# A change to a kernel

A Trainium2 kernel in raw Bass. Each change is traced through the code before it is run; then its result is given, and at the end why.

## The inputs

From the reference program:

~~~python
kernel_name = 'mk_gnn_ffn_d1_gnn_r32_94fe14'
~~~

The reference program's inputs, by name, type and shape:

~~~text
x: float32 [625, 512]
src: int32 [20000]
dst: int32 [20000]
L0_gnn_W: float32 [512, 512]
L0_gnn_b_w: float32 [512]
L0_gnn_a: float32 [1024]
L0_gnn_b_a: float32 []
L0_ffn_Wr: float32 [512, 8]
L0_ffn_br: float32 [8]
L0_ffn_W1: float32 [8, 512, 512]
L0_ffn_b1: float32 [8, 512]
L0_ffn_W2: float32 [8, 512, 512]
L0_ffn_b2: float32 [8, 512]
~~~

## The kernel

This version passes the check below. Parts that the changes do not touch are left out, as marked.

~~~python
from contextlib import ExitStack
import concourse.bass as bass
from concourse import mybir
F32 = mybir.dt.float32
BF16 = mybir.dt.bfloat16
I32 = mybir.dt.int32
U32 = mybir.dt.uint32
ALU = mybir.AluOpType
ACT = mybir.ActivationFunctionType
AX_X = mybir.AxisListType.X
N = 625
D = 512
E = 20000
NE = 8
NB = 5
BP = N // NB
KB = D // 128
EPS = 1e-5
SLOPE = 0.2
MAX_W = 3e38
MIN_DEN = 1e-38
CH = 128
NCH = -(-E // CH)
TAIL = E - (NCH - 1) * CH
STEP = N * CH // E
WIN = 24
BEFORE = 10
GN = 100
GC = GN // STEP
NG = -(-N // GN)
NP = NG * GN
GW = GN * NB
WC = WIN * NB
BAT = 5
NBAT = -(-NCH // BAT)
RB = 16
RING = RB * BAT
OHW = CH + WC
CAP = 128
ROUNDS = -(-N // CAP)
ROW = D + 5
GATE, TOK, MEAN, VAR, RSTD = D, D + 1, D + 2, D + 3, D + 4
HH = D // 2 + 1
FAR = 65536.0
BASE = 4096.0
NO_TOKEN = 1 << 20
WBUF = 4
def gnn_ffn(nc, x, src, dst, w_gnn, b_w, a, b_a, w_r, b_r, w1, b1, w2, b2, out):
    ctx = ExitStack()
    with ctx:
        def sb(name, shape, dt=F32):
            return ctx.enter_context(nc.sbuf_tensor(name, shape, dt))
        def sem(name):
            return ctx.enter_context(nc.semaphore(name))
        rows = sb("rows", [BP, NB, ROW])
        xn = sb("xn", [BP, NB, D])
        xnT = sb("xnT", [128, KB, N])
        hx = sb("hx", [BP, NB, D + 3])
        wexp_xsT = sb("wexp_xsT", [128, NB * NP])
        wexp = wexp_xsT[0:BP, :].rearrange("p (k n) -> p k n", k=NB)
        wt_fill = sb("wt_fill", [128, NB * NP])
        fill = wt_fill[:, 0:ROW]
        wt = wt_fill[0:BP, :].rearrange("p (k n) -> p k n", k=NB)
        e2_diag = sb("e2_diag", [BP, 2 * N])
        e2 = e2_diag[:, :].rearrange("p (s n) -> p s n", s=2)
        diag = e2_diag[:, 0:N].rearrange("p (k n) -> p k n", k=NB)
        wg = sb("wg", [128, KB, D + 2])
        a_bc = sb("a_bc", [128, 2, D])
        bw_bc = sb("bw_bc", [128, D + 2])
        ba_bc = sb("ba_bc", [128, 1])
# ... lines 71 to 84 left out
        edge_i = sb("edge_i", [128, 2, 2, CH], I32)
        edge_f = sb("edge_f", [128, 2, 2, CH])
        key_f = sb("key_f", [128, 2, 2, CH])
        hi_f = sb("hi_f", [128, 2, CH])
        keyT = sb("keyT", [128, 2, NCH])
# ... lines 90 to 98 left out
        ones_f = sb("ones_f", [128, 128])
        ones_b = sb("ones_b", [128, 128], BF16)
        zeros_b = sb("zeros_b", [128, 512], BF16)
        ident = sb("ident", [128, 128])
# ... lines 103 to 105 left out
        stats = sb("stats", [BP, 2, 6])
        mv = sb("mv", [BP, NB, 2])
        rstd1 = sb("rstd1", [BP, NB])
        vare = sb("vare", [BP, NB])
        minus_half = sb("minus_half", [BP, 1])
        junk = wexp_xsT[:, 0:D]
        s_low = sb("s_low", [BP, NB])
        minus_wr = sb("minus_wr", [BP, NE])
        den = sb("den", [BP, 2, 2])
        first_slot = sb("first_slot", [BP, NE])
        raw = sb("raw", [BP, NB, NE])
        lg = sb("lg", [BP, NB, NE])
        mx = sb("mx", [BP, NB])
# ... lines 119 to 128 left out
        slot_i = sb("slot_i", [BP, NB], I32)
        novr = sb("novr", [BP, 1])
        xs_dram = nc.dram_tensor("xs_dram", [NE * CAP, ROW], F32, kind="Internal").ap()
        pb = [ctx.enter_context(nc.psum_tensor(f"pb{i}", [128, 512], F32)) for i in range(8)]
        turn_bank = [pb[6], pb[7]]
        key_bank = pb[5]
        bad_sum = pb[4][0:1, 0:1]
        b1_ps = pb[4][:, 0:NE * KB]
        wr_ps = pb[4][0:BP, 64:64 + NE]
        h_bank = [(pb[0], pb[1]), (pb[2], pb[3])]
        sdst_bank = pb[6]
        sdst_last = pb[7][:, 0:BP]
        count_bank = [pb[4], pb[5], pb[0], pb[1], pb[2], pb[3], pb[4]]
# ... lines 142 to 146 left out
        xsT_bank = [pb[1], pb[2]]
        l1_bank = [(pb[3], pb[4]), (pb[5], pb[6])]
        l2_bank = [pb[7], pb[0]]
        x_loaded = [sem(f"x_loaded{b}") for b in range(NB)]
        edges_loaded = sem("edges_loaded")
        edges_padded = sem("edges_padded")
        wg_loaded = sem("wg_loaded")
        a_loaded = sem("a_loaded")
        small_loaded = sem("small_loaded")
        b2_loaded = sem("b2_loaded")
        w_loaded = [sem(f"w_loaded{e}") for e in range(NE)]
        fill_made = sem("fill_made")
        fill_stored = sem("fill_stored")
        pool_chain = sem("pool_chain")
        consts_made = sem("consts_made")
        dve_chain = sem("dve_chain")
        keys_made = sem("keys_made")
        keys_turned = sem("keys_turned")
        keys_copied = sem("keys_copied")
        bad_made = sem("bad_made")
        bad_summed = sem("bad_summed")
# ... lines 168 to 170 left out
        rstd_ready = sem("rstd_ready")
        xn_turned = sem("xn_turned")
        xnT_ready = sem("xnT_ready")
        sdst_done = sem("sdst_done")
        diag_ready = sem("diag_ready")
        s_low_ready = sem("s_low_ready")
        bw_ready = sem("bw_ready")
        wa_ready = sem("wa_ready")
        minus_wr_ready = sem("minus_wr_ready")
        wr_summed = sem("wr_summed")
        x2_ready = sem("x2_ready")
        shift_ready = sem("shift_ready")
        logits_done = sem("logits_done")
# ... lines 184 to 188 left out
        h_done = sem("h_done")
        h_copied = sem("h_copied")
# ... lines 191 to 223 left out
        out_written = sem("out_written")
        block = ctx.enter_context(nc.Block())
        def rows_of(t, b, w=D):
            return t[b * BP:(b + 1) * BP, 0:w]
        @block.sync
        def _(sp):
            sp.wait_ge(edges_padded, 2)
            ef = NCH - 1 - 128
            for s, t in enumerate((src, dst)):
                sp.dma_start(edge_i[:, s, 0, :], t[0:128 * CH].rearrange("(p c) -> p c", c=CH)).then_inc(edges_loaded, 16)
                sp.dma_start(edge_i[0:ef, s, 1, :],
                             t[128 * CH:(NCH - 1) * CH].rearrange("(p c) -> p c", c=CH)).then_inc(edges_loaded, 16)
                sp.dma_start(edge_i[ef:ef + 1, s, 1, 0:TAIL], t[(NCH - 1) * CH:E].unsqueeze(0)).then_inc(edges_loaded, 16)
            for b in range(NB):
                sp.dma_start(rows[:, b, 0:D], rows_of(x, b)).then_inc(x_loaded[b], 16)
            sp.dma_start(wg[:, :, 0:D], w_gnn.rearrange("(k p) n -> p k n", p=128)).then_inc(wg_loaded, 16)
            def load_weights(r, e):
                n = r * NE + e
                if not (isinstance(n, int) and n < WBUF):
                    sp.wait_ge(l2_done, n - WBUF + 1)
                sp.dma_start(w1_sb[:, e % WBUF, :, :],
                             w1[e].rearrange("(k p) f -> p k f", p=128)).then_inc(w_loaded[e], 16)
                sp.dma_start(w2_sb[:, e % WBUF, :, :],
                             w2[e].rearrange("(k p) f -> p k f", p=128)).then_inc(w_loaded[e], 16)
            def load_slots(r):
                sp.wait_ge(rows_scattered, (r + 1) * (16 * NB))
                for e in range(NE):
                    sp.dma_start(xs[:, e, :], xs_dram[e * CAP:(e + 1) * CAP, :]).then_inc(xs_loaded[e], 16)
            for e in range(WBUF):
                load_weights(0, e)
            sp.wait_ge(wt_done, NG)
            sp.dma_start(b2_bc, b2.partition_broadcast(128)).then_inc(b2_loaded, 16)
            load_slots(0)
            for e in range(WBUF, NE):
                load_weights(0, e)
            sp.wait_ge(over_flag, 1)
            more = sp.value_load(flags[0:1, 1:2])
            with sp.If(more != 0):
                with sp.Fori(1, ROUNDS) as r:
                    for e in range(WBUF):
                        load_weights(r, e)
                    sp.wait_ge(out_written, r * (16 * NE))
                    load_slots(r)
                    for e in range(WBUF, NE):
                        load_weights(r, e)
        @block.gpsimd
        def _(pool):
            chain = [0]
            def link(ins):
                chain[0] += 1
                ins.then_inc(pool_chain, 1)
                pool.wait_ge(pool_chain, chain[0])
            nc.gpsimd.memset(edge_i[:, 0, 1, :], -1).then_inc(edges_padded, 1)
            nc.gpsimd.memset(edge_i[:, 1, 1, :], N - 1).then_inc(edges_padded, 1)
            nc.gpsimd.memset(ones_f[:, :], 1.0)
            link(nc.gpsimd.memset(ident[:, :], 0.0))
            nc.gpsimd.affine_select(out=ident[:, :], in_=ident[:, :], compare_op=ALU.not_equal, fill=1.0,
                                    base=0, pattern=[[-1, 128]], channel_multiplier=1).then_inc(consts_made, 1)
            nc.gpsimd.iota(iota_b[:, :], pattern=[[1, CH]], base=0, channel_multiplier=0,
                           allow_small_or_imprecise_dtypes=True)
            nc.gpsimd.iota(shift[:, :], pattern=[[STEP * NB, NCH]], base=-BEFORE * NB, channel_multiplier=0,
                           allow_small_or_imprecise_dtypes=True).then_inc(consts_made, 1)
            def inv_std(b, which, var, to):
                pool.wait_ge(var_ready, which * NB + b + 1)
                link(nc.gpsimd.tensor_scalar(vare[:, b:b + 1], var, EPS, None, ALU.add))
                nc.gpsimd.tensor_tensor(to, vare[:, b:b + 1], minus_half[:, :], ALU.pow).then_inc(rstd_ready, 1)
            link(nc.gpsimd.memset(minus_half[:, :], -0.5))
            for b in range(NB):
                inv_std(b, 0, mv[:, b, 1:2], rstd1[:, b:b + 1])
            nc.gpsimd.memset(zeros_b[:, :], 0.0)
            nc.gpsimd.memset(ones_b[:, :], 1.0).then_inc(consts_made, 1)
            nc.gpsimd.memset(wexp[:, :, N:NP], 0.0)
            nc.gpsimd.memset(hx[:, :, D + 2:D + 3], 1.0).then_inc(consts_made, 1)
            nc.gpsimd.memset(fill[:, :], 0.0).then_inc(pool_chain, 1)
            chain[0] += 1
            pool.wait_ge(pool_chain, chain[0])
            nc.gpsimd.memset(fill[:, TOK:TOK + 1].bitcast(I32), NO_TOKEN).then_inc(fill_made, 1)
            nc.gpsimd.iota(rows[:, :, TOK:TOK + 1].bitcast(I32), pattern=[[BP, NB], [0, 1]], base=0, channel_multiplier=1)
            nc.gpsimd.iota(first_slot[:, :], pattern=[[CAP, NE]], base=-int(BASE), channel_multiplier=0,
# ... lines 303 to 335 left out
            scatter_out(0)
            pool.wait_ge(out_written, 16 * NE)
            pool.wait_ge(over_flag, 1)
            more = pool.value_load(flags[0:1, 1:2])
            with pool.If(more != 0):
                with pool.Fori(1, ROUNDS) as r:
                    for b in range(NB):
                        scatter_rows(r, b)
                    scatter_out(r)
                    pool.wait_ge(out_written, r * (16 * NE) + 16 * NE)
                nc.gpsimd.engine_nop()
        @block.scalar
        def _(act):
            act.dma_start(a_bc[:, :, :], a.rearrange("(t n) -> t n", t=2).partition_broadcast(128)).then_inc(a_loaded, 16)
            act.dma_start(bw_bc[:, 0:D], b_w.partition_broadcast(128)).then_inc(a_loaded, 16)
            act.dma_start(ba_bc[:, :], b_a.partition_broadcast(128)).then_inc(a_loaded, 16)
            act.dma_start(wr_sb[:, :, :], w_r.rearrange("(k p) n -> p k n", p=128)).then_inc(small_loaded, 16)
            act.dma_start(br_bc[:, :], b_r.partition_broadcast(BP)).then_inc(small_loaded, 16)
            act.dma_start(b1_row[:, :], b1.rearrange("e (k p) -> (e k) p", p=128)).then_inc(small_loaded, 16)
            act.wait_ge(keys_turned, 1)
            nc.scalar.copy(keyT[:, :, :], key_bank[:, 0:2 * NCH].rearrange("p (s c) -> p s c", s=2)).then_inc(keys_copied, 1)
            for b in range(NB):
                act.wait_ge(xn_turned, b + 1)
                nc.scalar.copy(xnT[:, :, b * BP:(b + 1) * BP],
                               turn_bank[b % 2][:, 0:KB * BP].rearrange("p (k n) -> p k n", k=KB)).then_inc(xnT_ready, 1)
            act.wait_ge(b1_turned, 1)
            nc.scalar.copy(b1T[:, :], b1_ps).then_inc(b1T_ready, 1)
            act.wait_ge(fill_made, 1)
            act.dma_start(xs_dram.rearrange("(e p) r -> p e r", p=CAP),
                          fill[:, :].unsqueeze(1).to_broadcast([128, NE, ROW])).then_inc(fill_stored, 16)
            for k in range(NB):
                act.wait_ge(h_done, k + 1)
                for t in range(2):
                    last = nc.scalar.copy(hx[:, k, t * HH:(t + 1) * HH], h_bank[k % 2][t][0:BP, 0:HH])
                last.then_inc(h_copied, 1)
            act.wait_ge(sdst_done, 1)
            n0 = 4 * BP
            for k in range(NB):
                act.wait_ge(s_low_ready, k + 1)
                nc.scalar.activation(wexp[:, k, 0:n0], sdst_bank[0:BP, 0:n0], ACT.Exp, bias=hx[:, k, D + 1:D + 2])
                nc.scalar.activation(wexp[:, k, n0:N], sdst_last[0:BP, :], ACT.Exp,
                                     bias=hx[:, k, D + 1:D + 2]).then_inc(exp_done, 1)
                if k >= 2:
                    act.wait_ge(wexp_ready, k - 1)
                nc.scalar.activation(e2[:, k % 2, 0:n0], sdst_bank[0:BP, 0:n0], ACT.Exp,
                                     bias=s_low[:, k:k + 1], scale=SLOPE)
                nc.scalar.activation(e2[:, k % 2, n0:N], sdst_last[0:BP, :], ACT.Exp,
                                     bias=s_low[:, k:k + 1], scale=SLOPE).then_inc(exp_done, 1)
            def copy_x2T(b):
                act.wait_ge(xn2_turned, b + 1)
                nc.scalar.copy(xnT[:, :, b * BP:(b + 1) * BP],
                               turn2_bank[b % 2][:, 0:KB * BP].rearrange("p (k n) -> p k n", k=KB)).then_inc(xn2T_ready, 1)
            def gate(b):
                act.wait_ge(shift_ready, b + 1)
                nc.scalar.activation(gate_e[:, b, :], shifted[:, b, :], ACT.Exp,
                                     accum_out=gsum[:, b:b + 1]).then_inc(gates_exp, 1)
            for b in range(NB):
                copy_x2T(b)
                gate(b)
            def round_act(r):
                for e in range(NE):
                    def n(back=0):
                        return r * NE + e + 1 - back
                    act.wait_ge(xs_turned, n())
                    if not (isinstance(r, int) and e < 2):
                        act.wait_ge(l1_done, n(2))
                    nc.scalar.copy(xsT[:, e % 2, :, :],
                                   xsT_bank[e % 2][:, :].rearrange("p (k n) -> p k n", k=KB)).then_inc(xsT_ready, 1)
                    if e >= 1:
                        relu(r, e - 1)
                relu(r, NE - 1)
            def relu(r, e):
                act.wait_ge(l1_half, r * NE + e + 1)
                if not (isinstance(r, int) and e < 2):
                    act.wait_ge(l2_done, r * NE + e - 1)
                for f in range(2):
                    last = nc.scalar.activation(h1T[:, e % 2, f, :], l1_bank[e % 2][0][:, f * CAP:(f + 1) * CAP], ACT.Relu,
                                                bias=b1T[:, e * KB + f:e * KB + f + 1])
                last.then_inc(relu_act, 1)
            round_act(0)
            act.wait_ge(over_flag, 1)
            more = act.value_load(flags[0:1, 1:2])
            with act.If(more != 0):
# ... lines 419 to 421 left out
        def _(dve):
            chain = [0]
            def link(ins):
                chain[0] += 1
                ins.then_inc(dve_chain, 1)
                dve.wait_ge(dve_chain, chain[0])
            dve.wait_ge(edges_loaded, 6 * 16)
            link(nc.vector.tensor_copy(edge_f[:, :, :, :], edge_i[:, :, :, :]))
            srcf, dstf = edge_f[:, 0, :, :], edge_f[:, 1, :, :]
            link(nc.vector.tensor_scalar(hi_f[:, :, :], srcf, float(BP), None, ALU.is_ge))
            for k in range(2, NB):
                link(nc.vector.scalar_tensor_tensor(hi_f[:, :, :], srcf, float(BP * k), hi_f[:, :, :], ALU.is_ge, ALU.add))
            nc.vector.scalar_tensor_tensor(key_f[:, 0, :, :], hi_f[:, :, :], -float(BP), srcf, ALU.mult, ALU.add)
            nc.vector.scalar_tensor_tensor(key_f[:, 1, :, :], dstf, float(NB), hi_f[:, :, :], ALU.mult,
                                           ALU.add).then_inc(keys_made, 1)
            def dot_a(row, t, to):
                link(nc.vector.tensor_tensor_reduce(out=junk[:, :], in0=row, in1=a_bc[:, t, :], scale=1.0, scalar=0.0,
                                                    op0=ALU.mult, op1=ALU.add, accum_out=to))
            def normalise_block(b):
                dve.wait_ge(rstd_ready, b + 1)
                nc.vector.tensor_scalar(xn[:, b, :], rows[:, b, 0:D], mv[:, b, 0:1], rstd1[:, b:b + 1], ALU.subtract,
                                        ALU.mult).then_inc(xn_ready, 1)
            for b in range(NB):
                dve.wait_ge(x_loaded[b], 16)
                link(nc.vector.bn_stats(stats[:, b % 2, :], rows[:, b, 0:D]))
                nc.vector.bn_aggr(mv[:, b, :], stats[:, b % 2, :]).then_inc(var_ready, 1)
                if b >= 1:
                    normalise_block(b - 1)
            normalise_block(NB - 1)
            dve.wait_ge(a_loaded, 48)
            for t in range(2):
                dot_a(bw_bc[:, 0:D], t, bw_bc[:, D + t:D + t + 1])
            nc.vector.tensor_tensor(bw_bc[:, D + 1:D + 2], bw_bc[:, D + 1:D + 2], ba_bc[:, :], ALU.add).then_inc(bw_ready, 1)
            dve.wait_ge(wg_loaded, 16)
            for k in range(KB):
                for t in range(2):
                    dot_a(wg[:, k, 0:D], t, wg[:, k, D + t:D + t + 1])
            dve.sem_inc(wa_ready, 1)
            dve.wait_ge(keys_copied, 1)
            dve.wait_ge(consts_made, 2)
            link(nc.vector.tensor_tensor(keyrel[:, :], keyT[:, 1, :], shift[:, :], ALU.subtract))
            for s, t in enumerate((keyT[:, 0, :], keyrel[:, :])):
                link(nc.vector.tensor_copy(key_d[:, s, :, :], t.unsqueeze(2).to_broadcast([128, NCH, 2])))
            def onehots(q):
                n = min(BAT, NCH - q * BAT)
                if q >= RB:
                    dve.wait_ge(onehots_free, q - RB + 1)
                to = ring[:, (q % RB) * BAT:(q % RB) * BAT + n, :]
                for s, c0, w in ((0, 0, CH), (1, CH, WC)):
                    shape = [128, n, w // 2, 2]
                    ins = nc.vector.tensor_tensor(
                        to[:, :, c0:c0 + w].rearrange("p c (w t) -> p c w t", t=2),
                        iota_b[:, 0:w].rearrange("p (w t) -> p w t", t=2).unsqueeze(1).to_broadcast(shape),
                        key_d[:, s, q * BAT:q * BAT + n, :].unsqueeze(2).to_broadcast(shape), ALU.is_equal)
                ins.then_inc(onehots_made, 1)
            def weigh(g, ready, ps, done):
                at = bass.ds(g * GN, GN)
                dve.wait_ge(*ready)
                nc.vector.scalar_tensor_tensor(wt[:, :, at], wexp[:, :, at], MAX_W,
                                               ps[0:BP, 0:GW].rearrange("p (n k) -> p k n", k=NB),
                                               ALU.min, ALU.mult).then_inc(done, 1)
            def weigh_band(g):
                weigh(g, (counts_done, g + 1), count_bank[g], wt_done)
            def whole_exp(k):
                dve.wait_ge(exp_done, 2 * (k + 1))
                nc.vector.tensor_tensor(wexp[:, k, 0:N], wexp[:, k, 0:N], e2[:, k % 2, :],
                                        ALU.max).then_inc(wexp_ready, 1)
            for q in range(RB):
                onehots(q)
                if q == 0:
                    link(nc.vector.tensor_scalar(clipped[:, :], keyrel[:, :], 0.0, float(WC - 1), ALU.max, ALU.min))
                    link(nc.vector.tensor_tensor(clipped[:, :], clipped[:, :], keyrel[:, :], ALU.not_equal))
                    nc.vector.tensor_reduce(bad[:, :], clipped[:, :], AX_X, ALU.add).then_inc(bad_made, 1)
                if q == RB - 1:
                    dve.wait_ge(bad_summed, 1)
                    dve.wait_ge(wr_summed, 1)
                    nc.vector.tensor_copy(flags[0:1, 0:1], bad_sum).then_inc(bad_flag, 1)
                    nc.vector.tensor_scalar(minus_wr[:, :], wr_ps, -1.0, None, ALU.mult).then_inc(minus_wr_ready, 1)
            for k in range(NB):
                dve.wait_ge(h_copied, k + 1)
                nc.vector.tensor_scalar(diag[:, k, :], ident[0:BP, 0:BP], hx[:, k, D:D + 1], None,
                                        ALU.mult).then_inc(diag_ready, 1)
            q = RB
            for k in range(NB):
                for _ in range(2):
                    onehots(q)
# ... lines 508 to 534 left out
            def add_gnn(b):
                pa, pc = agg_bank[b % 2]
                dve.wait_ge(agg_done, b + 1)
                link(nc.vector.tensor_scalar(den[:, b % 2, 0:1], pc[0:BP, HH:HH + 1], MIN_DEN, None, ALU.max))
                link(nc.vector.reciprocal(den[:, b % 2, 1:2], den[:, b % 2, 0:1]))
                nc.vector.scalar_tensor_tensor(rows[:, b, 0:HH], pa[0:BP, 0:HH], den[:, b % 2, 1:2], rows[:, b, 0:HH],
                                               ALU.mult, ALU.add)
                nc.vector.scalar_tensor_tensor(rows[:, b, HH:D], pc[0:BP, 0:D - HH], den[:, b % 2, 1:2],
                                               rows[:, b, HH:D], ALU.mult, ALU.add).then_inc(x2_ready, 1)
                dve.wait_ge(x2_ready, b + 1)
                link(nc.vector.bn_stats(stats[:, b % 2, :], rows[:, b, 0:D]))
                nc.vector.bn_aggr(rows[:, b, MEAN:MEAN + 2], stats[:, b % 2, :]).then_inc(var_ready, 1)
            def choose(b):
                dve.wait_ge(logits_done, b + 1)
                dve.wait_ge(var_ready, NB + b + 1)
                link(nc.vector.scalar_tensor_tensor(raw[:, b, :], minus_wr[:, :], rows[:, b, MEAN:MEAN + 1],
                                                    logit_bank[0:BP, b * NE:(b + 1) * NE], ALU.mult, ALU.add))
                dve.wait_ge(rstd_ready, NB + b + 1)
                link(nc.vector.scalar_tensor_tensor(lg[:, b, :], raw[:, b, :], rows[:, b, RSTD:RSTD + 1], br_bc[:, :],
                                                    ALU.mult, ALU.add))
                link(nc.vector.tensor_reduce(mx[:, b:b + 1], lg[:, b, :], AX_X, ALU.max))
                link(nc.vector.scalar_tensor_tensor(cand[:, b, :], lg[:, b, :], mx[:, b:b + 1], first_slot[:, :],
                                                    ALU.is_equal, ALU.mult))
                link(nc.vector.tensor_reduce(emin[:, b:b + 1], cand[:, b, :], AX_X, ALU.min))
                nc.vector.tensor_scalar(hot[:, b, :], cand[:, b, :], emin[:, b:b + 1], None,
                                        ALU.is_equal).then_inc(hot_ready, 1)
                nc.vector.tensor_scalar(shifted[:, b, :], lg[:, b, :], mx[:, b:b + 1], None,
                                        ALU.subtract).then_inc(shift_ready, 1)
            def find_slot(b):
                dve.wait_ge(gates_exp, b + 1)
                nc.vector.reciprocal(rows[:, b, GATE:GATE + 1], gsum[:, b:b + 1])
                dve.wait_ge(hot_ready, b + 1)
                dve.wait_ge(ranks_done, b + 1)
                link(nc.vector.tensor_tensor_reduce(out=prod[:, b, :], in0=rank_bank[0:BP, b * NE:(b + 1) * NE],
                                                    in1=hot[:, b, :], scale=1.0, scalar=BASE, op0=ALU.mult, op1=ALU.add,
                                                    accum_out=rank[:, b:b + 1]))
                link(nc.vector.tensor_scalar(over[:, b:b + 1], rank[:, b:b + 1], BASE + CAP, FAR, ALU.is_ge, ALU.mult))
                nc.vector.scalar_tensor_tensor(slot_i[:, b:b + 1], rank[:, b:b + 1], emin[:, b:b + 1], over[:, b:b + 1],
                                               ALU.add, ALU.add).then_inc(slots_ready, 1)
            dve.wait_ge(small_loaded, 48)
            dve.wait_ge(consts_made, 5)
            dve.wait_ge(minus_wr_ready, 1)
            for b in range(NB):
                add_gnn(b)
                if b >= 1:
                    choose(b - 1)
                    find_slot(b - 1)
            choose(NB - 1)
            find_slot(NB - 1)
            nc.vector.tensor_reduce(novr[:, :], over[:, :], AX_X, ALU.add).then_inc(over_made, 1)
            dve.wait_ge(over_summed, 1)
            nc.vector.tensor_copy(flags[0:1, 1:2], over_sum).then_inc(over_flag, 1)
            def round_dve(r, step):
                static = isinstance(r, int)
                def n(e):
                    return r * NE + e + 1
                def normalise(e):
                    dve.wait_ge(xs_loaded[e], r * 16 + 16)
                    if not (static and e < 2):
                        dve.wait_ge(xs_turned, n(e) - 2)
                    nc.vector.tensor_scalar(xs_n[:, e % 2, :], xs[:, e, 0:D], xs[:, e, MEAN:MEAN + 1],
                                            xs[:, e, RSTD:RSTD + 1], ALU.subtract, ALU.mult).then_inc(xs_n_ready, 1)
                    dve.wait_ge(xs_n_ready, n(e))
                    nc.vector.scalar_tensor_tensor(xs[:, e, 0:D], b2_bc[:, e, :], xs[:, e, GATE:GATE + 1],
                                                   xs[:, e, 0:D], ALU.mult, ALU.add).then_inc(step, 1)
                def relu(e):
                    dve.wait_ge(l1_done, n(e))
                    if not (static and e < 2):
                        dve.wait_ge(l2_done, n(e) - 2)
                    for f in range(2, KB):
                        last = nc.vector.tensor_scalar(h1T[:, e % 2, f, :], l1_bank[e % 2][1][:, (f - 2) * CAP:(f - 1) * CAP],
                                                       b1T[:, e * KB + f:e * KB + f + 1], 0.0, ALU.add, ALU.max)
                    last.then_inc(relu_dve, 1)
                def finish(e):
                    dve.wait_ge(l2_done, n(e))
                    dve.wait_ge(step, n(e))
                    nc.vector.scalar_tensor_tensor(xs[:, e, 0:D], l2_bank[e % 2][:, :], xs[:, e, GATE:GATE + 1],
                                                   xs[:, e, 0:D], ALU.mult, ALU.add).then_inc(y_ready, 1)
                normalise(0)
                normalise(1)
                for e in range(NE):
                    relu(e)
                    if e + 2 < NE:
                        normalise(e + 2)
                    if e >= 1:
                        finish(e - 1)
                finish(NE - 1)
# ... lines 622 to 627 left out
            with dve.If(more != 0):
                with dve.Fori(1, ROUNDS) as r:
                    dve.wait_ge(rows_scattered, r * (16 * NB))
                    nc.vector.tensor_scalar(rank[:, :], rank[:, :], -float(CAP), None, ALU.add).then_inc(round_chain, 1)
                    dve.wait_ge(round_chain, r * 4 - 3)
                    nc.vector.tensor_scalar(over[:, :], rank[:, :], BASE + CAP, FAR, ALU.is_ge, ALU.mult).then_inc(round_chain, 1)
                    nc.vector.scalar_tensor_tensor(under[:, :], rank[:, :], BASE, emin[:, :], ALU.is_lt,
                                                   ALU.mult).then_inc(round_chain, 1)
                    dve.wait_ge(round_chain, r * 4 - 1)
                    nc.vector.scalar_tensor_tensor(over[:, :], under[:, :], -FAR, over[:, :], ALU.mult,
                                                   ALU.add).then_inc(round_chain, 1)
                    dve.wait_ge(round_chain, r * 4)
                    nc.vector.tensor_tensor(over[:, :], over[:, :], emin[:, :], ALU.add).then_inc(slot_chain, 1)
                    dve.wait_ge(slot_chain, r)
                    nc.vector.tensor_tensor(slot_i[:, :], over[:, :], rank[:, :], ALU.add).then_inc(slots_ready, NB)
                    round_dve(r, b2_added)
        @block.tensor
        def _(pe):
            pe.wait_ge(consts_made, 1)
            pe.wait_ge(keys_made, 1)
            ef = NCH - 128
            for s in range(2):
                nc.tensor.transpose(key_bank[:, s * NCH:s * NCH + 128], key_f[:, s, 0, :], ident[:, :])
                last = nc.tensor.transpose(key_bank[:, s * NCH + 128:(s + 1) * NCH], key_f[0:ef, s, 1, :], ident[0:ef, 0:ef])
            last.then_inc(keys_turned, 1)
            for b in range(NB):
                pe.wait_ge(xn_ready, b + 1)
                if b >= 2:
                    pe.wait_ge(xnT_ready, b - 1)
                for k in range(KB):
                    last = nc.tensor.transpose(turn_bank[b % 2][:, k * BP:(k + 1) * BP], xn[:, b, k * 128:(k + 1) * 128],
                                               ident[0:BP, 0:BP])
                last.then_inc(xn_turned, 1)
            pe.wait_ge(small_loaded, 48)
            nc.tensor.transpose(b1_ps, b1_row[:, :], ident[0:NE * KB, 0:NE * KB]).then_inc(b1_turned, 1)
            def project(b):
                if b >= 2:
                    pe.wait_ge(h_copied, b - 1)
                for t in range(2):
                    to, at = h_bank[b % 2][t][0:BP, 0:HH], slice(t * HH, (t + 1) * HH)
                    nc.tensor.matmul(to, ones_f[0:1, 0:BP], bw_bc[0:1, at], start=True, stop=False)
                    for k in range(KB):
                        last = nc.tensor.matmul(to, xnT[:, k, b * BP:(b + 1) * BP], wg[:, k, at], start=False,
                                                stop=(k == KB - 1))
                last.then_inc(h_done, 1)
            pe.wait_ge(bw_ready, 1)
            pe.wait_ge(wa_ready, 1)
            for b in range(NB):
                pe.wait_ge(xnT_ready, b + 1)
                project(b)
            pe.wait_ge(b1T_ready, 1)
            pe.wait_ge(bad_made, 1)
            nc.tensor.matmul(bad_sum, bad[:, :], ones_f[:, 0:1], start=True, stop=True).then_inc(bad_summed, 1)
            for k in range(KB):
                last = nc.tensor.matmul(wr_ps, ones_f[:, 0:BP], wr_sb[:, k, :], start=(k == 0), stop=(k == KB - 1),
                                        skip_group_check=True)
            last.then_inc(wr_summed, 1)
            def opens_bank(g):
                if g < 2:
                    pe.wait_ge(bad_flag, 1)
                    pe.wait_ge(minus_wr_ready, 1)
                    pe.wait_ge(keys_copied, 1)
                elif g < NG - 1:
                    pe.wait_ge(h_copied, NB)
                else:
                    pe.wait_ge(wt_done, 1)
# ... lines 694 to 715 left out
            def repeat_sdst():
                for k in range(NB):
                    pe.wait_ge(diag_ready, k + 1)
                    to = sdst_bank[0:BP, k * BP:(k + 1) * BP] if k < 4 else sdst_last[0:BP, :]
                    last = nc.tensor.matmul(to, ones_f[0:BP, 0:BP], diag[:, k, :], start=True, stop=True)
                last.then_inc(sdst_done, 1)
# ... lines 722 to 740 left out
            def aggregate(b, k):
                if k == 0:
                    pe.wait_ge(wt_done, min(-(-BP * (b + 1) // GN), NG))
                    if b >= 2:
                        pe.wait_ge(x2_ready, b - 1)
                pa, pc = agg_bank[b % 2]
                lhs = wt[:, k, b * BP:(b + 1) * BP]
                nc.tensor.matmul(pa[0:BP, 0:HH], lhs, hx[:, k, 0:HH], start=(k == 0), stop=(k == NB - 1))
                last = nc.tensor.matmul(pc[0:BP, 0:HH + 1], lhs, hx[:, k, HH:2 * HH + 1], start=(k == 0), stop=(k == NB - 1))
                if k == NB - 1:
                    last.then_inc(agg_done, 1)
            def turn2(b):
                pe.wait_ge(x2_ready, b + 1)
                if b == 0:
                    pe.wait_ge(wt_done, NG)
                if b >= 2:
                    pe.wait_ge(xn2T_ready, b - 1)
                for k in range(KB):
                    last = nc.tensor.transpose(turn2_bank[b % 2][:, k * BP:(k + 1) * BP], rows[:, b, k * 128:(k + 1) * 128],
                                               ident[0:BP, 0:BP])
                last.then_inc(xn2_turned, 1)
            def route(b):
                pe.wait_ge(xn2T_ready, b + 1)
                if b >= 1:
                    pe.wait_ge(hot_ready, b)
                for k in range(KB):
                    last = nc.tensor.matmul(logit_bank[0:BP, b * NE:(b + 1) * NE], xnT[:, k, b * BP:(b + 1) * BP],
                                            wr_sb[:, k, :], start=(k == 0), stop=(k == KB - 1))
                last.then_inc(logits_done, 1)
            def order(b):
                pe.wait_ge(hot_ready, b + 1)
                if b >= 1:
                    pe.wait_ge(slots_ready, b)
                to = rank_bank[0:BP, b * NE:(b + 1) * NE]
                for t in range(b):
                    nc.tensor.matmul(to, ones_b[0:BP, 0:BP], hot[:, t, :], start=(t == 0), stop=False)
                nc.tensor.matmul(to, lower[:, :], hot[:, b, :], start=(b == 0), stop=True).then_inc(ranks_done, 1)
            pe.wait_ge(consts_made, 5)
            for b in range(NB):
                for k in range(NB):
                    if k == 1 and b >= 2:
                        order(b - 2)
                    if k == 3 and b >= 1:
                        turn2(b - 1)
                    aggregate(b, k)
                if b >= 1:
                    route(b - 1)
            turn2(NB - 1)
            order(NB - 2)
            route(NB - 1)
            order(NB - 1)
            pe.wait_ge(over_made, 1)
            nc.tensor.matmul(over_sum, novr[:, :], ones_f[0:BP, 0:1], start=True, stop=True).then_inc(over_summed, 1)
            def round_pe(r):
                static = isinstance(r, int)
                def n(e):
                    return r * NE + e + 1
                def turn(e):
                    pe.wait_ge(xs_n_ready, n(e))
                    if not (static and e < 2):
                        pe.wait_ge(xsT_ready, n(e) - 2)
                    for k in range(KB):
                        last = nc.tensor.transpose(xsT_bank[e % 2][:, k * CAP:(k + 1) * CAP],
                                                   xs_n[:, e % 2, k * 128:(k + 1) * 128], ident[:, :])
                    last.then_inc(xs_turned, 1)
                def layer1(e):
                    pe.wait_ge(xsT_ready, n(e))
# ... lines 808 to 843 left out
_INS = ['x', 'src', 'dst', 'L0_gnn_W', 'L0_gnn_b_w', 'L0_gnn_a', 'L0_gnn_b_a', 'L0_ffn_Wr', 'L0_ffn_br', 'L0_ffn_W1',
        'L0_ffn_b1', 'L0_ffn_W2', 'L0_ffn_b2']
def kernel(**inputs):
# ... lines 847 to 852 left out
    for name in _INS:
# ... lines 854 to 857 left out
        args.append(nc.dram_tensor(f"in_{name}_dram", a.shape, _mybir.dt.from_np(a.dtype), kind="ExternalInput").ap())
    args.append(nc.dram_tensor("out_0_dram", (N, D), _mybir.dt.float32, kind="ExternalOutput").ap())
# ... lines 860 to 863 left out
~~~

## The check

Each version is built for the chip and then run in the instruction-level simulator with its race detector on. The run must end, and the outputs must be finite and agree with the reference within bounds. A version can fail by a data race, a semaphore race, a deadlock, NaN or inf, wrong values, a read of memory that it has not written, or a refusal by the build. The simulator fills memory that was never written with NaN and refuses most reads of bytes that still belong to an earlier tile.

## Change 1, to the kernel above

~~~diff
--- before.py
+++ after.py
@@ -22,6 +22,7 @@
 CH = 128
 NCH = -(-E // CH)
 TAIL = E - (NCH - 1) * CH
+HC = (NCH - 1) // 2
 STEP = N * CH // E
 WIN = 24
 BEFORE = 10
@@ -60,6 +61,7 @@
         wexp = wexp_xsT[0:BP, :].rearrange("p (k n) -> p k n", k=NB)
         wt_fill = sb("wt_fill", [128, NB * NP])
         fill = wt_fill[:, 0:ROW]
+        a_row = wt_fill[0:1, ROW:ROW + 3 * D].rearrange("p (t n) -> p t n", t=3)
         wt = wt_fill[0:BP, :].rearrange("p (k n) -> p k n", k=NB)
         e2_diag = sb("e2_diag", [BP, 2 * N])
         e2 = e2_diag[:, :].rearrange("p (s n) -> p s n", s=2)
@@ -109,6 +111,7 @@
         vare = sb("vare", [BP, NB])
         minus_half = sb("minus_half", [BP, 1])
         junk = wexp_xsT[:, 0:D]
+        junk_p = wt_fill[:, ROW + 3 * D:ROW + 5 * D].rearrange("p (t n) -> p t n", t=2)
         s_low = sb("s_low", [BP, NB])
         minus_wr = sb("minus_wr", [BP, NE])
         den = sb("den", [BP, 2, 2])
@@ -132,6 +135,7 @@
         pb = [ctx.enter_context(nc.psum_tensor(f"pb{i}", [128, 512], F32)) for i in range(8)]
         turn_bank = [pb[6], pb[7]]
         key_bank = pb[5]
+        spread_bank = [pb[0], pb[1], pb[2]]
         bad_sum = pb[4][0:1, 0:1]
         b1_ps = pb[4][:, 0:NE * KB]
         wr_ps = pb[4][0:BP, 64:64 + NE]
@@ -150,14 +154,16 @@
         x_loaded = [sem(f"x_loaded{b}") for b in range(NB)]
         edges_loaded = sem("edges_loaded")
         edges_padded = sem("edges_padded")
-        wg_loaded = sem("wg_loaded")
+        wg_loaded = [sem(f"wg_loaded{k}") for k in range(KB)]
         a_loaded = sem("a_loaded")
+        ba_loaded = sem("ba_loaded")
         small_loaded = sem("small_loaded")
         b2_loaded = sem("b2_loaded")
         w_loaded = [sem(f"w_loaded{e}") for e in range(NE)]
         fill_made = sem("fill_made")
         fill_stored = sem("fill_stored")
         pool_chain = sem("pool_chain")
+        ones_made = sem("ones_made")
         consts_made = sem("consts_made")
         dve_chain = sem("dve_chain")
         keys_made = sem("keys_made")
@@ -174,7 +180,9 @@
         sdst_done = sem("sdst_done")
         diag_ready = sem("diag_ready")
         s_low_ready = sem("s_low_ready")
-        bw_ready = sem("bw_ready")
+        spread_done = sem("spread_done")
+        spread_copied = sem("spread_copied")
+        wa_pool = sem("wa_pool")
         wa_ready = sem("wa_ready")
         minus_wr_ready = sem("minus_wr_ready")
         wr_summed = sem("wr_summed")
@@ -227,16 +235,10 @@
             return t[b * BP:(b + 1) * BP, 0:w]
         @block.sync
         def _(sp):
-            sp.wait_ge(edges_padded, 2)
-            ef = NCH - 1 - 128
-            for s, t in enumerate((src, dst)):
-                sp.dma_start(edge_i[:, s, 0, :], t[0:128 * CH].rearrange("(p c) -> p c", c=CH)).then_inc(edges_loaded, 16)
-                sp.dma_start(edge_i[0:ef, s, 1, :],
-                             t[128 * CH:(NCH - 1) * CH].rearrange("(p c) -> p c", c=CH)).then_inc(edges_loaded, 16)
-                sp.dma_start(edge_i[ef:ef + 1, s, 1, 0:TAIL], t[(NCH - 1) * CH:E].unsqueeze(0)).then_inc(edges_loaded, 16)
             for b in range(NB):
                 sp.dma_start(rows[:, b, 0:D], rows_of(x, b)).then_inc(x_loaded[b], 16)
-            sp.dma_start(wg[:, :, 0:D], w_gnn.rearrange("(k p) n -> p k n", p=128)).then_inc(wg_loaded, 16)
+            for k in range(KB):
+                sp.dma_start(wg[:, k, 0:D], w_gnn[k * 128:(k + 1) * 128, :]).then_inc(wg_loaded[k], 16)
             def load_weights(r, e):
                 n = r * NE + e
                 if not (isinstance(n, int) and n < WBUF):
@@ -273,9 +275,9 @@
                 chain[0] += 1
                 ins.then_inc(pool_chain, 1)
                 pool.wait_ge(pool_chain, chain[0])
-            nc.gpsimd.memset(edge_i[:, 0, 1, :], -1).then_inc(edges_padded, 1)
-            nc.gpsimd.memset(edge_i[:, 1, 1, :], N - 1).then_inc(edges_padded, 1)
-            nc.gpsimd.memset(ones_f[:, :], 1.0)
+            nc.gpsimd.memset(edge_i[:, 0, :, :], -1).then_inc(edges_padded, 1)
+            nc.gpsimd.memset(edge_i[:, 1, :, :], N - 1).then_inc(edges_padded, 1)
+            nc.gpsimd.memset(ones_f[:, :], 1.0).then_inc(ones_made, 1)
             link(nc.gpsimd.memset(ident[:, :], 0.0))
             nc.gpsimd.affine_select(out=ident[:, :], in_=ident[:, :], compare_op=ALU.not_equal, fill=1.0,
                                     base=0, pattern=[[-1, 128]], channel_multiplier=1).then_inc(consts_made, 1)
@@ -290,6 +292,10 @@
             link(nc.gpsimd.memset(minus_half[:, :], -0.5))
             for b in range(NB):
                 inv_std(b, 0, mv[:, b, 1:2], rstd1[:, b:b + 1])
+            pool.wait_ge(spread_copied, 1)
+            pool.wait_ge(wg_loaded[KB - 1], 16)
+            for t in range(2):
+                nc.gpsimd.tensor_tensor(junk_p[:, t, :], wg[:, KB - 1, 0:D], a_bc[:, t, :], ALU.mult).then_inc(wa_pool, 1)
             nc.gpsimd.memset(zeros_b[:, :], 0.0)
             nc.gpsimd.memset(ones_b[:, :], 1.0).then_inc(consts_made, 1)
             nc.gpsimd.memset(wexp[:, :, N:NP], 0.0)
@@ -346,28 +352,36 @@
                 nc.gpsimd.engine_nop()
         @block.scalar
         def _(act):
-            act.dma_start(a_bc[:, :, :], a.rearrange("(t n) -> t n", t=2).partition_broadcast(128)).then_inc(a_loaded, 16)
-            act.dma_start(bw_bc[:, 0:D], b_w.partition_broadcast(128)).then_inc(a_loaded, 16)
-            act.dma_start(ba_bc[:, :], b_a.partition_broadcast(128)).then_inc(a_loaded, 16)
+            act.dma_start(a_row[:, 0:2, :], a.rearrange("(o t n) -> o t n", o=1, t=2)).then_inc(a_loaded, 16)
+            act.dma_start(a_row[:, 2, :], b_w.unsqueeze(0)).then_inc(a_loaded, 16)
+            act.wait_ge(edges_padded, 2)
+            for s, t in enumerate((src, dst)):
+                act.dma_start(edge_i[0:HC, s, :, :],
+                              t[0:2 * HC * CH].rearrange("(h p c) -> p h c", p=HC, c=CH)).then_inc(edges_loaded, 16)
+                act.dma_start(edge_i[HC:HC + 1, s, 1, 0:TAIL], t[2 * HC * CH:E].unsqueeze(0)).then_inc(edges_loaded, 16)
+            act.dma_start(ba_bc[:, :], b_a.partition_broadcast(128)).then_inc(ba_loaded, 16)
             act.dma_start(wr_sb[:, :, :], w_r.rearrange("(k p) n -> p k n", p=128)).then_inc(small_loaded, 16)
             act.dma_start(br_bc[:, :], b_r.partition_broadcast(BP)).then_inc(small_loaded, 16)
             act.dma_start(b1_row[:, :], b1.rearrange("e (k p) -> (e k) p", p=128)).then_inc(small_loaded, 16)
-            act.wait_ge(keys_turned, 1)
-            nc.scalar.copy(keyT[:, :, :], key_bank[:, 0:2 * NCH].rearrange("p (s c) -> p s c", s=2)).then_inc(keys_copied, 1)
+            act.wait_ge(spread_done, 1)
+            for t in range(2):
+                nc.scalar.copy(a_bc[:, t, :], spread_bank[t][:, :])
+            nc.scalar.copy(bw_bc[:, 0:D], spread_bank[2][:, :]).then_inc(spread_copied, 1)
             for b in range(NB):
                 act.wait_ge(xn_turned, b + 1)
                 nc.scalar.copy(xnT[:, :, b * BP:(b + 1) * BP],
                                turn_bank[b % 2][:, 0:KB * BP].rearrange("p (k n) -> p k n", k=KB)).then_inc(xnT_ready, 1)
+            for t in range(2):
+                act.wait_ge(wa_pool, t + 1)
+                nc.scalar.activation(junk_p[:, t, :], junk_p[:, t, :], ACT.Copy,
+                                     accum_out=wg[:, KB - 1, D + t:D + t + 1]).then_inc(wa_ready, 1)
+            act.wait_ge(keys_turned, 1)
+            nc.scalar.copy(keyT[:, :, :], key_bank[:, 0:2 * NCH].rearrange("p (s c) -> p s c", s=2)).then_inc(keys_copied, 1)
             act.wait_ge(b1_turned, 1)
             nc.scalar.copy(b1T[:, :], b1_ps).then_inc(b1T_ready, 1)
             act.wait_ge(fill_made, 1)
             act.dma_start(xs_dram.rearrange("(e p) r -> p e r", p=CAP),
                           fill[:, :].unsqueeze(1).to_broadcast([128, NE, ROW])).then_inc(fill_stored, 16)
-            for k in range(NB):
-                act.wait_ge(h_done, k + 1)
-                for t in range(2):
-                    last = nc.scalar.copy(hx[:, k, t * HH:(t + 1) * HH], h_bank[k % 2][t][0:BP, 0:HH])
-                last.then_inc(h_copied, 1)
             act.wait_ge(sdst_done, 1)
             n0 = 4 * BP
             for k in range(NB):
@@ -389,8 +403,10 @@
                 act.wait_ge(shift_ready, b + 1)
                 nc.scalar.activation(gate_e[:, b, :], shifted[:, b, :], ACT.Exp,
                                      accum_out=gsum[:, b:b + 1]).then_inc(gates_exp, 1)
-            for b in range(NB):
-                copy_x2T(b)
+            copy_x2T(0)
+            for b in range(NB):
+                if b + 1 < NB:
+                    copy_x2T(b + 1)
                 gate(b)
             def round_act(r):
                 for e in range(NE):
@@ -425,15 +441,17 @@
                 chain[0] += 1
                 ins.then_inc(dve_chain, 1)
                 dve.wait_ge(dve_chain, chain[0])
-            dve.wait_ge(edges_loaded, 6 * 16)
-            link(nc.vector.tensor_copy(edge_f[:, :, :, :], edge_i[:, :, :, :]))
-            srcf, dstf = edge_f[:, 0, :, :], edge_f[:, 1, :, :]
-            link(nc.vector.tensor_scalar(hi_f[:, :, :], srcf, float(BP), None, ALU.is_ge))
-            for k in range(2, NB):
-                link(nc.vector.scalar_tensor_tensor(hi_f[:, :, :], srcf, float(BP * k), hi_f[:, :, :], ALU.is_ge, ALU.add))
-            nc.vector.scalar_tensor_tensor(key_f[:, 0, :, :], hi_f[:, :, :], -float(BP), srcf, ALU.mult, ALU.add)
-            nc.vector.scalar_tensor_tensor(key_f[:, 1, :, :], dstf, float(NB), hi_f[:, :, :], ALU.mult,
-                                           ALU.add).then_inc(keys_made, 1)
+            def make_keys():
+                live = slice(0, HC + 1)
+                dve.wait_ge(edges_loaded, 4 * 16)
+                link(nc.vector.tensor_copy(edge_f[live, :, :, :], edge_i[live, :, :, :]))
+                srcf, dstf, hi = edge_f[live, 0, :, :], edge_f[live, 1, :, :], hi_f[live, :, :]
+                link(nc.vector.tensor_scalar(hi, srcf, float(BP), None, ALU.is_ge))
+                for k in range(2, NB):
+                    link(nc.vector.scalar_tensor_tensor(hi, srcf, float(BP * k), hi, ALU.is_ge, ALU.add))
+                nc.vector.scalar_tensor_tensor(key_f[live, 0, :, :], hi, -float(BP), srcf, ALU.mult, ALU.add)
+                nc.vector.scalar_tensor_tensor(key_f[live, 1, :, :], dstf, float(NB), hi, ALU.mult,
+                                               ALU.add).then_inc(keys_made, 1)
             def dot_a(row, t, to):
                 link(nc.vector.tensor_tensor_reduce(out=junk[:, :], in0=row, in1=a_bc[:, t, :], scale=1.0, scalar=0.0,
                                                     op0=ALU.mult, op1=ALU.add, accum_out=to))
@@ -448,15 +466,17 @@
                 if b >= 1:
                     normalise_block(b - 1)
             normalise_block(NB - 1)
-            dve.wait_ge(a_loaded, 48)
-            for t in range(2):
-                dot_a(bw_bc[:, 0:D], t, bw_bc[:, D + t:D + t + 1])
-            nc.vector.tensor_tensor(bw_bc[:, D + 1:D + 2], bw_bc[:, D + 1:D + 2], ba_bc[:, :], ALU.add).then_inc(bw_ready, 1)
-            dve.wait_ge(wg_loaded, 16)
-            for k in range(KB):
+            dve.wait_ge(spread_copied, 1)
+            for k in range(KB - 1):
+                dve.wait_ge(wg_loaded[k], 16)
                 for t in range(2):
                     dot_a(wg[:, k, 0:D], t, wg[:, k, D + t:D + t + 1])
             dve.sem_inc(wa_ready, 1)
+            make_keys()
+            for t in range(2):
+                dot_a(bw_bc[:, 0:D], t, bw_bc[:, D + t:D + t + 1])
+            dve.wait_ge(ba_loaded, 16)
+            link(nc.vector.tensor_tensor(bw_bc[:, D + 1:D + 2], bw_bc[:, D + 1:D + 2], ba_bc[:, :], ALU.add))
             dve.wait_ge(keys_copied, 1)
             dve.wait_ge(consts_made, 2)
             link(nc.vector.tensor_tensor(keyrel[:, :], keyT[:, 1, :], shift[:, :], ALU.subtract))
@@ -486,8 +506,17 @@
                 dve.wait_ge(exp_done, 2 * (k + 1))
                 nc.vector.tensor_tensor(wexp[:, k, 0:N], wexp[:, k, 0:N], e2[:, k % 2, :],
                                         ALU.max).then_inc(wexp_ready, 1)
+            def keep_h(k):
+                dve.wait_ge(h_done, k + 1)
+                for t in range(2):
+                    at = slice(t * HH, (t + 1) * HH)
+                    last = nc.vector.tensor_tensor(hx[:, k, at], h_bank[k % 2][t][0:BP, 0:HH], bw_bc[0:BP, at], ALU.add)
+                last.then_inc(h_copied, 1)
+            KEEP = {2: 0, 7: 1, 12: 2}
             for q in range(RB):
                 onehots(q)
+                if q in KEEP:
+                    keep_h(KEEP[q])
                 if q == 0:
                     link(nc.vector.tensor_scalar(clipped[:, :], keyrel[:, :], 0.0, float(WC - 1), ALU.max, ALU.min))
                     link(nc.vector.tensor_tensor(clipped[:, :], clipped[:, :], keyrel[:, :], ALU.not_equal))
@@ -498,6 +527,8 @@
                     nc.vector.tensor_copy(flags[0:1, 0:1], bad_sum).then_inc(bad_flag, 1)
                     nc.vector.tensor_scalar(minus_wr[:, :], wr_ps, -1.0, None, ALU.mult).then_inc(minus_wr_ready, 1)
             for k in range(NB):
+                if k >= 3:
+                    keep_h(k)
                 dve.wait_ge(h_copied, k + 1)
                 nc.vector.tensor_scalar(diag[:, k, :], ident[0:BP, 0:BP], hx[:, k, D:D + 1], None,
                                         ALU.mult).then_inc(diag_ready, 1)
@@ -577,9 +608,8 @@
             for b in range(NB):
                 add_gnn(b)
                 if b >= 1:
-                    choose(b - 1)
                     find_slot(b - 1)
-            choose(NB - 1)
+                choose(b)
             find_slot(NB - 1)
             nc.vector.tensor_reduce(novr[:, :], over[:, :], AX_X, ALU.add).then_inc(over_made, 1)
             dve.wait_ge(over_summed, 1)
@@ -643,13 +673,12 @@
                     round_dve(r, b2_added)
         @block.tensor
         def _(pe):
+            pe.wait_ge(ones_made, 1)
+            pe.wait_ge(a_loaded, 32)
+            for t in range(3):
+                last = nc.tensor.matmul(spread_bank[t][:, :], ones_f[0:1, :], a_row[:, t, :], start=True, stop=True)
+            last.then_inc(spread_done, 1)
             pe.wait_ge(consts_made, 1)
-            pe.wait_ge(keys_made, 1)
-            ef = NCH - 128
-            for s in range(2):
-                nc.tensor.transpose(key_bank[:, s * NCH:s * NCH + 128], key_f[:, s, 0, :], ident[:, :])
-                last = nc.tensor.transpose(key_bank[:, s * NCH + 128:(s + 1) * NCH], key_f[0:ef, s, 1, :], ident[0:ef, 0:ef])
-            last.then_inc(keys_turned, 1)
             for b in range(NB):
                 pe.wait_ge(xn_ready, b + 1)
                 if b >= 2:
@@ -665,16 +694,22 @@
                     pe.wait_ge(h_copied, b - 1)
                 for t in range(2):
                     to, at = h_bank[b % 2][t][0:BP, 0:HH], slice(t * HH, (t + 1) * HH)
-                    nc.tensor.matmul(to, ones_f[0:1, 0:BP], bw_bc[0:1, at], start=True, stop=False)
                     for k in range(KB):
-                        last = nc.tensor.matmul(to, xnT[:, k, b * BP:(b + 1) * BP], wg[:, k, at], start=False,
+                        last = nc.tensor.matmul(to, xnT[:, k, b * BP:(b + 1) * BP], wg[:, k, at], start=(k == 0),
                                                 stop=(k == KB - 1))
                 last.then_inc(h_done, 1)
-            pe.wait_ge(bw_ready, 1)
-            pe.wait_ge(wa_ready, 1)
+            pe.wait_ge(spread_copied, 1)
+            pe.wait_ge(wa_ready, 3)
             for b in range(NB):
                 pe.wait_ge(xnT_ready, b + 1)
                 project(b)
+                if b == 0:
+                    pe.wait_ge(keys_made, 1)
+                    for s in range(2):
+                        for h in range(2):
+                            last = nc.tensor.transpose(key_bank[:, s * NCH + h * HC:s * NCH + h * HC + HC + h],
+                                                       key_f[0:HC + h, s, h, :], ident[0:HC + h, 0:HC + h])
+                    last.then_inc(keys_turned, 1)
             pe.wait_ge(b1T_ready, 1)
             pe.wait_ge(bad_made, 1)
             nc.tensor.matmul(bad_sum, bad[:, :], ones_f[:, 0:1], start=True, stop=True).then_inc(bad_summed, 1)
@@ -778,15 +813,15 @@
             pe.wait_ge(consts_made, 5)
             for b in range(NB):
                 for k in range(NB):
-                    if k == 1 and b >= 2:
+                    if b >= 1 and k == 2:
+                        turn2(b - 1)
+                    if b >= 1 and k == 4:
+                        route(b - 1)
+                    if b >= 2 and k == 1:
                         order(b - 2)
-                    if k == 3 and b >= 1:
-                        turn2(b - 1)
                     aggregate(b, k)
-                if b >= 1:
-                    route(b - 1)
+            order(NB - 2)
             turn2(NB - 1)
-            order(NB - 2)
             route(NB - 1)
             order(NB - 1)
             pe.wait_ge(over_made, 1)
~~~

### Trace

1. Hunks in order.
- `HC = (NCH - 1) // 2`. Views `a_row` and `junk_p` inside `wt_fill`, and `spread_bank` = pb[0..2].
- Semaphores: `wg_loaded` becomes a list. `ba_loaded`, `ones_made`, `spread_done`, `spread_copied` and `wa_pool` are new, and `bw_ready` goes.
- sync: edge loads leave, and `wg` loads in KB pieces.
- gpsimd: full `edge_i` memsets, `ones_made`, two products into `junk_p`.
- scalar: row loads, edge loads, spread copies, accumulating copies, `keyT` copy later, `hx` copies removed, copy/gate order changed.
- vector: `make_keys` later and on 79 partitions, `dot_a` split, `keep_h` with `KEEP`, `choose`/`find_slot` order.
- tensor: spread matmuls, bias matmul removed, key transposes after `project(0)`, new turn2/route/order places.

2. Edge indices. NCH = 157, TAIL = 32, HC = 78, and 2·78·128 = 19968 = 156·128. The rearrange `"(h p c) -> p h c"` puts chunk h·78+p at partition p, half h. The tail goes to partition 78, half 1, which is chunk 156. The transposes write columns s·157+0..77 (h=0) and s·157+78..156 (h=1, 79 columns), so 157 columns per side in the old chunk order. Row 78, half 0 holds memset values, is computed on and is never transposed. The last 96 entries of the tail row keep -1 and N-1, since the memsets now cover both halves and `act.wait_ge(edges_padded, 2)` precedes the loads. Four DMAs give 64, and `edges_loaded, 4 * 16` is the full total.

3. Byte ranges in `wt_fill` (3500 columns): fill 0..516, `a_row` 517..2052, `junk_p` 2053..3076. They are disjoint and in bounds. Could a later `wt` write overtake their users? `a_row` is read by PE, then `spread_done`, ACT, `spread_copied`, DVE. `junk_p` is written by Pool, then `wa_pool`, ACT, `wa_ready`, PE's wait for 3, `h_done`, and DVE's `keep_h`, all before `weigh`. Both chains end on the engine that writes `wt`.

4. Spread. Each matmul is K=1: `ones_f[0:1, :]` by a 512-column row, filling one 2 KiB bank exactly. PE waits `ones_made, 1` and `a_loaded, 32` (two DMAs, the whole total). ACT makes three copies and the last increments `spread_copied`. The Trainium skill (PSUM page) says that ScalarE's queue is strict FIFO, so the third completion covers the first two. pb[0..2] are rewritten only by `project`, behind `pe.wait_ge(spread_copied, 1)`. DVE and Pool both wait for it before reading `a_bc`.

5. Who writes the last `wg` columns? DVE does k=0..2, and `dve.sem_inc(wa_ready, 1)` follows a link wait. For k=3 Pool multiplies in SBUF (legal, no PSUM) after `wg_loaded[KB - 1]`, and ACT sums through `accum_out` into `wg[:, 3, D + t]`. ACT waits `wa_pool` 1, then 2. `wa_ready` is mixed: DVE 1, ACT 2. The only wait shown is for 3, the total, so no subset can satisfy it. Copy with an accumulator output is an ordinary ACTIVATE; in-place input and output match element by element.

6. Bias by another route. Before, `hx` = x·wg + bw through PE. Now `keep_h` adds `bw_bc[0:BP, at]` for 0:257 and 257:514, including columns D and D+1. Columns D and D+1 are written by `dot_a` and by the linked add after `ba_loaded, 16`, all earlier on DVE with chain waits. `keep_h` has one PSUM input and one SBUF input, which is legal. Values agree: s = x·(W a) + bw·a, plus b_a in column D+1. Group flags: start now falls at k == 0, stop at k == 3.

7. Startup progress. DVE runs stats and normalise, waits `spread_copied`, posts its `wa_ready`, then makes keys. ACT does five `xnT` copies, two accumulations, and only then waits `keys_turned`. PE's transposes need xn and `xnT_ready`, then b1 is turned, `wa_ready` 3 is met, `project(0)` runs, `keys_made` is met and the keys are turned. ACT copies the keys and DVE goes on. Nothing PE needs before `keys_turned` sits behind ACT's wait for it.

8. `h_copied` now comes from DVE. `project(2)` needs 1, posted at q=2; `project(3)` needs 2, at q=7; `project(4)` needs 3, at q=12. `keep_h(0)` needs `h_done` 1, `keep_h(1)` 2, `keep_h(2)` 3, each available. At q=15 DVE waits `bad_summed` and `wr_summed`, which PE posts after `project(4)`, with `b1T_ready` from ACT and `bad_made` from q=0 already reachable. `keep_h(3)` and `keep_h(4)` then run before any `onehots` that waits for `onehots_free`. `opens_bank(2)` needs `h_copied` 5, and these two posts do not depend on `count`.

9. ACT formerly wrote `hx` itself and now reads `hx[:, k, D+1]` as bias. Is it still ordered? `act.wait_ge(sdst_done, 1)` follows PE's wait for `diag_ready` 5, which DVE posts after every `keep_h`. The read is closed. `junk` (columns 0..511) against the Pool pad memset (k=0: 625..699) is disjoint, and the later exponentials sit behind the same `sdst_done`.

10. New tail order, first trips. DVE: add 0, choose 0, add 1, find 0, choose 1. `choose(0)` needs `route(0)`, which PE reaches at b=1, k=4 after `turn2(0)` (x2_ready 1, ACT copy 0). `find_slot(0)` needs gate 0, which follows copy 1, which needs `turn2(1)` at b=2, k=2. That needs x2_ready 2, already posted by add 1. `order(0)` before it needs only hot_ready 1. `choose(1)` needs `route(1)` at b=2, k=4, behind hot_ready 1 and xn2T_ready 2.

11. Middle trip, b=3: `order(1)` needs hot 2 and slots 1, both posted. `turn2(2)` needs x2_ready 3 from add 2, whose agg_done 3 came at the end of b=2. Copy 2 then frees gate 1 for find 1. Last: `order(3)` needs hot 4 and slots 3 (find 2 precedes choose 3). `turn2(4)` needs x2_ready 5 from add 4, which precedes find 3; copy 4 frees gate 3. `route(4)` has hot 4, choose 4 gives hot 5, and `order(4)` has slots 4. ACT's gate 4 has no copy before it. The chain ends.

12. PSUM in that tail: `route(b)` still waits `hot_ready, b`, after DVE's read of the previous logits. `order(b)` waits `slots_ready, b`, after the previous rank read. The definitions of `logit_bank`, `rank_bank`, `turn2_bank` and `agg_bank` are in left-out lines, so their separation is not shown. Pool's second `inv_std` calls and `scatter_rows` placement are also unseen. In the printed order, find b-1 still precedes choose b, and add b precedes both.

13. Weighing. No printed line gives a cycle, an unordered access or a wrong index. The riskiest new access is the `junk_p` / `a_row` reuse of bytes that `wt` overwrites, closed by `pe.wait_ge(wa_ready, 3)` followed by `dve.wait_ge(h_done, k + 1)`. The remaining risk is in unseen bank assignments and Pool's order. The forecast is a pass.

Verdict before the run: it passes the check (chance of passing: 88 in 100).

### Result

The version passed the check.

## Why change 1 passed

A near version failed with a data race:

~~~text
RaceCondition: Single-core race (core 0)
WRITE(wexp_xsT) without proper synchronization with prior op WRITE(wexp_xsT) which is Pool instruction #24, but this WRITE is only synchronized with Pool instructions through #22.
Prior Instruction I-197 :  PL TensorTensor wait:S[wg_loaded3]>=16 out=[dt.float32@wexp_xsT_set+512:[[3500, 128], [1, 512]]] in=[dt.float32@wg_set+1542:[[2056, 128], [1, 512]], dt.float32@a_bc_set:[[1024, 128], [1, 512]]] op=AluOpType.mult  update:S[wa_pool]++1
Current Instruction I-201 :  PL Memset out=[dt.float32@wexp_xsT_set+625:[[3500, 125], [700, 5], [1, 75]]] mode=Const constant=0 
~~~

From that version to this one:

~~~diff
--- before.py
+++ after.py
@@ -112,5 +112,5 @@
         minus_half = sb("minus_half", [BP, 1])
         junk = wexp_xsT[:, 0:D]
-        junk_p = wexp_xsT[:, D:3 * D].rearrange("p (t n) -> p t n", t=2)
+        junk_p = wt_fill[:, ROW + 3 * D:ROW + 5 * D].rearrange("p (t n) -> p t n", t=2)
         s_low = sb("s_low", [BP, NB])
         minus_wr = sb("minus_wr", [BP, NE])
~~~

The place that could most easily have broken is Pool's new scratch `junk_p`, written just ahead of Pool's own memsets with no `link`. Here it occupies columns 2053..3076 of `wt_fill`; `fill` ends at 516 and `a_row` at 2052, so neither the `fill` memsets nor `memset(wexp[:, :, N:NP], 0.0)` touches it. After ACT's in-place copies, only `wt` is shown overwriting it. ACT's accumulating copies raise `wa_ready`, PE passes `pe.wait_ge(wa_ready, 3)`, `h_done` follows, and DVE waits for it in `keep_h` before `weigh`.

The near version placed `junk_p` at `wexp_xsT` columns 512..1535. The pad memset writes 625..699 and 1325..1399, one range inside each product. The message names the first pair: I-197 at offset 512 and I-201 at offset 625, with I-201 synchronized only through Pool #22 while the product is #24.

The deciding rule is the message's, and the Trainium skill's GPSIMD page agrees that consecutive Pool instructions are no barrier between cores. Both operands start at partition 0, so each core likely writes its own partitions in order, and the named pair is likely harmless on a chip. The same memset is also unordered with ACT's reads of `junk_p`; zeros there would likely spoil the k=3 sums in `wg` (not run).

The trace in hindsight. The forecast was right. Step 3 decided it: its ranges 0..516, 517..2052 and 2053..3076 recount correctly, and it carries `junk_p` through `wa_ready` and `h_done` to DVE's `wt` writes. Step 9 places the pad memset at 625..699 for k=0 and compares it with `junk`, the neighbouring scratch that stays in `wexp_xsT`. Step 4 is false in one clause: `project` is not the only later writer of pb[0..2], since `count_bank` lists all three, `xsT_bank` is pb[1] and pb[2], and `l2_bank` holds pb[0]. The slip is harmless, because `project` is the first to rewrite them and PE passes `pe.wait_ge(spread_copied, 1)` before it. Step 12 left the separation of `logit_bank`, `rank_bank`, `turn2_bank` and `agg_bank`, and Pool's later calls, to unprinted lines; the pass settles these for the simulator only, and settles the tail order of steps 10 and 11 likewise.

To carry over. When a change gives one Pool instruction a scratch view inside a shared buffer, write out its column range and compare it with every later write to that buffer, Pool's own unlinked memsets included, and with the other engine's read of the scratch.
